# Attention walk rebuilt around paired transposes: new placement of scores, chunks, projections, layernorm steps and exponential flushes

A Trainium2 kernel in raw Bass, reviewed for correctness before it was run.

## The reference

~~~python
import numpy as np
import jax
import jax.numpy as jnp
def _softmax(x, axis=-1):
    return jax.nn.softmax(x, axis=axis)
def _gelu(x):
    return jax.nn.gelu(x, approximate=True)
def _silu(x):
    return jax.nn.silu(x)
def _sigmoid(x):
    return jax.nn.sigmoid(x)
def _layernorm(x, axis=-1, eps=1e-05):
    m = jnp.mean(x, axis=axis, keepdims=True)
    v = jnp.var(x, axis=axis, keepdims=True)
    return (x - m) / jnp.sqrt(v + eps)
def _scatter_add(tgt, idx, src, axis=0):
    return tgt.at[idx].add(src)
def _segment_sum(src, seg, n):
    return jax.ops.segment_sum(src, seg, n)
kernel_name = 'mk_adaln_d1_jaxref_r8_d33931'
def setup_inputs(seed: int=0):
    np.random.seed(seed)
    _w = jnp.asarray
    def _L0_attn_setup():
        import jax, jax.numpy as jnp
        import numpy as np
        B, S, HID = (1, 512, 256)
        NH, NKV, D = (16, 4, 128)
        QPG = NH // NKV
        GROUP = (QPG + 2) * D
        TOTAL = NKV * GROUP
        key = jax.random.key(seed)
        k0, k1, k2 = jax.random.split(key, 3)
        x = jax.random.normal(k0, (B, S, HID), dtype=jnp.float32)
        weight_qkv = jax.random.normal(k1, (TOTAL, HID), dtype=jnp.float32) * 0.02
        weight_proj = jax.random.normal(k2, (HID, NH * D), dtype=jnp.float32) * 0.02
        return {'x': x, 'weight_qkv': weight_qkv, 'weight_proj': weight_proj}
    _L0_attn_in = _L0_attn_setup()
    def _L0_ffn_setup():
        import jax, jax.numpy as jnp
        import numpy as np
        HIDDEN = 256
        INTER = 1024
        SCALE = 64.0
        def fwht(x):
            orig_shape = x.shape
            n = orig_shape[-1]
            x = x.reshape(-1, n)
            h = 1
            while h < n:
                x = x.reshape(-1, n // (2 * h), 2, h)
                a, b = (x[:, :, 0, :], x[:, :, 1, :])
                x = jnp.stack([a + b, a - b], axis=2).reshape(-1, n)
                h *= 2
            return (x / jnp.sqrt(jnp.asarray(n, x.dtype))).reshape(orig_shape)
        key = jax.random.key(seed)
        ks = jax.random.split(key, 8)
        inp = jax.random.normal(ks[0], (4, 256, HIDDEN), dtype=jnp.float32)
        SU_ug = jnp.where(jax.random.bernoulli(ks[1], 0.5, (HIDDEN,)), 1.0, -1.0).astype(jnp.float32)
        SU_dp = jnp.where(jax.random.bernoulli(ks[2], 0.5, (INTER,)), 1.0, -1.0).astype(jnp.float32)
        Wscale_ug = jax.random.uniform(ks[3], (2 * INTER,), jnp.float32, 0.5, 1.5)
        Wscale_dp = jax.random.uniform(ks[4], (HIDDEN,), jnp.float32, 0.5, 1.5)
        W_up = jax.random.normal(ks[5], (INTER, HIDDEN), dtype=jnp.float32) * 0.02
        W_gate = jax.random.normal(ks[6], (INTER, HIDDEN), dtype=jnp.float32) * 0.02
        W_down = jax.random.normal(ks[7], (HIDDEN, INTER), dtype=jnp.float32) * 0.02
        return {'input': inp, 'SU_ug': SU_ug, 'SU_dp': SU_dp, 'Wscale_ug': Wscale_ug, 'Wscale_dp': Wscale_dp, 'W_up': W_up, 'W_gate': W_gate, 'W_down': W_down}
    _L0_ffn_in = _L0_ffn_setup()
    _L0_c = _w((lambda *s: np.random.randn(*s).astype(np.float32) * 0.05)(2, 256))
    _L0_wmod = _w((lambda *s: np.random.randn(*s).astype(np.float32) * 0.05)(256, 6 * 256) * 256 ** (-0.5))
    _d = {'L0_attn_x': _L0_attn_in['x'], 'L0_attn_weight_qkv': _L0_attn_in['weight_qkv'], 'L0_attn_weight_proj': _L0_attn_in['weight_proj'], 'L0_ffn_SU_ug': _L0_ffn_in['SU_ug'], 'L0_ffn_SU_dp': _L0_ffn_in['SU_dp'], 'L0_ffn_Wscale_ug': _L0_ffn_in['Wscale_ug'], 'L0_ffn_Wscale_dp': _L0_ffn_in['Wscale_dp'], 'L0_ffn_W_up': _L0_ffn_in['W_up'], 'L0_ffn_W_gate': _L0_ffn_in['W_gate'], 'L0_ffn_W_down': _L0_ffn_in['W_down'], 'L0_c': _L0_c, 'L0_wmod': _L0_wmod}
    _x0 = _d['L0_attn_x']
    _d['L0_attn_x'] = jax.random.normal(jax.random.fold_in(jax.random.key(seed), 1), (2, 1024, 256), dtype=_x0.dtype)
    del _x0
    return _d
def reference(L0_attn_x, L0_attn_weight_qkv, L0_attn_weight_proj, L0_ffn_SU_ug, L0_ffn_SU_dp, L0_ffn_Wscale_ug, L0_ffn_Wscale_dp, L0_ffn_W_up, L0_ffn_W_gate, L0_ffn_W_down, L0_c, L0_wmod):
    def _L0_attn_ref(x, weight_qkv, weight_proj):
        import jax, jax.numpy as jnp
        import numpy as np
        B, S, HID = (1, 512, 256)
        NH, NKV, D = (16, 4, 128)
        QPG = NH // NKV
        GROUP = (QPG + 2) * D
        TOTAL = NKV * GROUP
        b, s, _ = x.shape
        qkv = jnp.einsum('bsh,ph->bsp', x, weight_qkv).reshape(b, s, NKV, GROUP)
        q = qkv[..., :QPG * D].reshape(b, s, NKV, QPG, D)
        k = qkv[..., QPG * D:(QPG + 1) * D]
        v = qkv[..., (QPG + 1) * D:]
        scale = 1.0 / jnp.sqrt(jnp.float32(D))
        scores = jnp.einsum('bsgqd,btgd->bgqst', q, k) * scale
        causal = jnp.tril(jnp.ones((s, s), dtype=bool))
        scores = jnp.where(causal, scores, jnp.finfo(scores.dtype).min)
        attn = jax.nn.softmax(scores, axis=-1)
        out = jnp.einsum('bgqst,btgd->bsgqd', attn, v)
        out = out.reshape(b, s, NH * D)
        return jnp.einsum('bse,he->bsh', out, weight_proj)
    def _L0_ffn_ref(input, SU_ug, SU_dp, Wscale_ug, Wscale_dp, W_up, W_gate, W_down):
        import jax, jax.numpy as jnp
        import numpy as np
        HIDDEN = 256
        INTER = 1024
        SCALE = 64.0
        def fwht(x):
            orig_shape = x.shape
            n = orig_shape[-1]
            x = x.reshape(-1, n)
            h = 1
            while h < n:
                x = x.reshape(-1, n // (2 * h), 2, h)
                a, b = (x[:, :, 0, :], x[:, :, 1, :])
                x = jnp.stack([a + b, a - b], axis=2).reshape(-1, n)
                h *= 2
            return (x / jnp.sqrt(jnp.asarray(n, x.dtype))).reshape(orig_shape)
        n = SU_ug.shape[0]
        x = input.reshape(-1, n)
        x = fwht(x * SU_ug) / SCALE
        x_up = x @ W_up.T * (Wscale_ug[:INTER] * SCALE)
        x_gate = x @ W_gate.T * (Wscale_ug[INTER:] * SCALE)
        x = jax.nn.silu(x_gate) * x_up
        x = fwht(x * SU_dp) / SCALE
        x = x @ W_down.T * (Wscale_dp * SCALE)
        return x.reshape(input.shape)
    x = L0_attn_x
    mod = (_silu(L0_c) @ L0_wmod).reshape(L0_c.shape[0], 6, 1, -1)
    sa, ca, ga, sb, cb, gb = (mod[:, 0], mod[:, 1], mod[:, 2], mod[:, 3], mod[:, 4], mod[:, 5])
    ga = (2 * (ga >= 0) - 1) * jnp.maximum(jnp.abs(ga), 0.25)
    gb = (2 * (gb >= 0) - 1) * jnp.maximum(jnp.abs(gb), 0.25)
    h = _layernorm(x, axis=-1) * (1 + ca) + sa
    x = x + ga * _L0_attn_ref(h, L0_attn_weight_qkv, L0_attn_weight_proj)
    h = _layernorm(x, axis=-1) * (1 + cb) + sb
    x = x + gb * _L0_ffn_ref(h, L0_ffn_SU_ug, L0_ffn_SU_dp, L0_ffn_Wscale_ug, L0_ffn_Wscale_dp, L0_ffn_W_up, L0_ffn_W_gate, L0_ffn_W_down)
    return x
_drawn_inputs = setup_inputs
def setup_inputs(seed=0):
    import zlib
    import numpy as np
    out = dict(_drawn_inputs(seed))
    spreads = {}
    factors = {}
    for name, (base, spread) in spreads.items():
        noise = np.random.default_rng([zlib.crc32(name.encode()), seed]).standard_normal(out[name].shape)
        drawn = base * np.exp(spread * noise) if base else spread * noise
        out[name] = jnp.asarray(drawn.astype(out[name].dtype))
    for name, factor in factors.items():
        out[name] = (out[name] * factor).astype(out[name].dtype)
    return out
~~~

## The kernel before

This version passed the check below.

Parts that the change does not touch are left out, as marked.

~~~python
import numpy as np
import concourse.bass as bass
from concourse import mybir
from contextlib import ExitStack
F32 = mybir.dt.float32
F32R = mybir.dt.float32r
ALU = mybir.AluOpType
ACT = mybir.ActivationFunctionType
AX = mybir.AxisListType
P = 128
B, SEQ, HID = 2, 1024, 256
NKV, QPG, D = 4, 4, 128
INTER = 1024
KH = HID // P
NT = SEQ // P
NM = INTER // P
CH = 512
CT = CH // P
NC_B = SEQ // CH
LP = 2
QB = 32
NQ = P // QB
WIDE = SEQ + P
WHOLE = 1
NP = NT // LP
GW = (QPG + 1) * D
GV = 2 * D
NV = NT // 2
SCALE = float(D) ** -0.5
EPS = 1e-5
MASKED = -1e30
TURNS = B * NKV
NW = NT // 2
WINDOWS = [(NT - 1 - p, p) for p in range(NW)]
HEAD = 3
UNITS = []
for big, small in WINDOWS:
    UNITS += [(big, j) for j in range(HEAD)] + [(small, j) for j in range(small + 1)] + [(big, j) for j in range(HEAD, big + 1)]
NU = len(UNITS)
LAST = {i: max(n for n, u in enumerate(UNITS) if u[0] == i) for i in range(NT)}
SCORED = [i for pair in WINDOWS for i in pair]
FINISHED = [i for big, small in WINDOWS for i in (small, big)]
SA, CA, GA, SB, CB, GB = range(6)
QS = [[("q", h, half) for h in range(QPG)] for half in range(2)]
VS = [("v", 0, n) for n in range(NV)]
CHUNKS_FIRST = [("k", 0, 0)] + QS[0] + [("k", 0, 1)] + QS[1] + VS
CHUNKS_EVEN = [("k", 0, 0), ("k", 0, 1)] + QS[1] + VS + QS[0]
CHUNKS_ODD = [("k", 0, 0), ("k", 0, 1)] + QS[1] + QS[0]
LAG = 2
def chunks(t):
    if t % 2:
        return CHUNKS_ODD
    return CHUNKS_EVEN if t else CHUNKS_FIRST
def window(i):
    return min(i, NT - 1 - i)
CHUNKS_AT = [(4, 4, 3, 3), (3, 3, 2, 2)]
def walk():
    def scores(t, i):
        return [(t, "S", i, h) for h in range(QPG)]
    s7 = scores(0, NT - 1)
    out = [(0, "C", 0, 0), (0, "C", 1, 0), (0, "C", 2, 0), (0, "L0", 0, 0), (0, "C", 3, 0), (0, "L0", 1, 0), (0, "LH0", 0, 0),
           (0, "C", 4, 0), (0, "M", 0, 0), (0, "G", 0, 0)]
    for k in range(4):
        out += [(0, "C", 5 + k, 0), (0, "GA", k, 0)]
    out += [(0, "C", 9, 0), (0, "WM", 0, 0), (0, "WP", 0, 0), (0, "C", 10, 0)] + s7[:2]
    out += [(0, "C", 11, 0)] + s7[2:] + [(0, "C", 12, 0), (0, "C", 13, 0)]
    for t in range(TURNS):
        s0, s6 = scores(t, 0), scores(t, NT - 2)
        rest = [(t - 1, "Y", i, 0) for i in WINDOWS[-1][::-1]] if t else []
        out += [(t, "VS", 0, 0)] + s0[3 if t else 0:] + rest[:1] + ([s6[0]] if t else []) + rest[1:]
        out += [(t, "WP", 0, 0)] if t else []
        behind, due = [], []
        def value():
            n = behind.pop(0)
            out.append((t, "V", n, 0))
            if due and due[0][0] == 1:
                out.append((t, "Y", due.pop(0)[1], 0))
            for row in due:
                row[0] -= 1
            if n == LAST[UNITS[n][0]]:
                due.append([3 if n >= NU - 3 else 2, UNITS[n][0]])
        for p, pair in enumerate(WINDOWS):
            units = [n for n, u in enumerate(UNITS) if u[0] in pair]
            fill = [[] for _ in units]
            if p + 1 < NW:
                for k, item in enumerate([item for i in WINDOWS[p + 1] for item in scores(t, i)][p == 0 and t > 0:]):
                    fill[k + (p == 0) * (1 if not t else (k > 1) + (k > 2))].append(item)
            elif t + 1 < TURNS:
                left = [(t + 1, "C", c, 0) for c in range(len(chunks(t + 1)))]
                for k, many in enumerate(CHUNKS_AT[(t + 1) % 2]):
                    fill[k] += left[:many]
                    del left[:many]
                for h, item in enumerate(scores(t + 1, NT - 1) + scores(t + 1, 0)[:1]):
                    fill[len(CHUNKS_AT[0]) + h].append(item)
                fill[1].append((t + 1, "WM", 0, 0))
            if p == 1:
                for k, what in ((0, "LF"), (3, "LN"), (5, "L"), (6, "LH"), (7, "LL")):
                    fill[k].append((t, what, 0, 0))
            if p == 2 and t + 1 < TURNS:
                fill[3].append((t, "W", 0, 0))
            if p == 3 and t == 1:
                for k in range(5):
                    fill[k + 3].append((t, "GB", k, 0))
            if t + 1 == TURNS and p < 3:
                fill[(6, 4, 4)[p]].append((t, "B", p, 0))
            if t + 1 == TURNS and p == 3:
                fill[5].append((t, "H", 0, 0))
            for n, extra in zip(units, fill):
                transposes = [item for item in extra if item[1] == "L"]
                extra = [item for item in extra if item[1] != "L"]
                out += extra[:1] + [(t, "T", n, 0)] + extra[1:]
                behind.append(n)
                if len(behind) > LAG:
                    value()
                out += transposes
        while behind:
            if len(behind) == LAG and t + 1 < TURNS:
                value()
                out += scores(t + 1, 0)[1:3]
            value()
        assert [i for _, i in due] == list(WINDOWS[-1][::-1])
    for n, i in enumerate(WINDOWS[-1][::-1]):
        out += [(TURNS - 1, "Y", i, 0), (TURNS - 1, "P", n, 0)]
    return out
WALK = walk()
TURNED = [(t, what, k) for t, what, n, _ in WALK for k in {"T": (n,), "L": (0,)}.get(what, ())]
PIECES = [0, 1, 4, 5, 2, 3]
FIRST = [("G", 0), ("P", 2), ("R", 0), ("G", 1), ("P", 3), ("R", 1), ("G", 2), ("R", 2), ("D", 0), ("P", 4), ("G", 3), ("R", 3),
         ("D", 1), ("P", 5), ("D", 2), ("G", 4), ("R", 4), ("D", 3), ("L", 0), ("G", 5), ("R", 5), ("D", 4), ("L", 1),
         ("G", 6), ("R", 6), ("D", 5), ("L", 2), ("G", 7), ("R", 7), ("L", 3), ("D", 6)]
def halves(i, h):
    n = i * P + (h + 1) * QB if i != WHOLE else (i + 1) * P
    return (2, n // 2) if n > CH else (1, n)
def build(nc, x_in, wqkv, wv, wproj, wmod, c_cols, wug, wdn, su_ug, su_dp, ws_ug, ws_dp, ident_in, mask_in, had_in, out):
    ctx = ExitStack()
    with ctx:
        def sb(name, shape, dt=F32):
            return ctx.enter_context(nc.sbuf_tensor(name, shape, dt))
        def sem(name):
            return ctx.enter_context(nc.semaphore(name))
        x = sb("x", [P, B * NT, HID])
        h_hi = sb("h_hi", [P, KH, B * SEQ], F32R)
        h_lo = sb("h_lo", [P, KH, B * SEQ], F32R)
        q_hi = sb("q_hi", [P, QPG, SEQ], F32R)
        q_lo = sb("q_lo", [P, QPG, SEQ], F32R)
        q_first = sb("q_first", [P, NQ, QPG, QB])
        k_first = sb("k_first", [P, P])
        k_hi = sb("k_hi", [P, SEQ], F32R)
        k_lo = sb("k_lo", [P, SEQ], F32R)
        v_hi = sb("v_hi", [P, NT, D], F32R)
        v_lo = sb("v_lo", [P, NT, D], F32R)
        prob = sb("prob", [P, 2, QPG, SEQ + P])
        pt_hi = sb("pt_hi", [P, 3, CH], F32R)
        pt_lo = sb("pt_lo", [P, 3, CH], F32R)
        o_hi = sb("o_hi", [P, 2, CH], F32R)
        o_lo = sb("o_lo", [P, 2, CH], F32R)
        wv_raw = sb("wv_raw", [P, KH, GV])
        w_raw = sb("w_raw", [P, KH, GW])
        w_hi = sb("w_hi", [P, KH, GW], F32R)
        w_lo = sb("w_lo", [P, KH, GW], F32R)
        wp_raw = sb("wp_raw", [P, QPG, HID])
        wp_hi = sb("wp_hi", [P, QPG, HID], F32R)
        wp_lo = sb("wp_lo", [P, QPG, HID], F32R)
        raw_down = sb("raw_down", [P, NM * HID])
        sum_dn, dif_dn = (sb(name, [P, 2, KH, HID])[:, :, :, :] for name in ("sum_down", "dif_down"))
        had_r = [sb(f"had_r{n}", [P, P], F32R)[:, :] for n in range(2)]
        ga_row = sb("ga_row", [P, B, HID])
        gb_row = sb("gb_row", [P, B, HID])
        ws_row = sb("ws_row", [P, HID])
        cols = sb("cols", [P, 6, KH, B])
        ident = sb("ident", [P, P])
        mask_f = sb("mask_f", [P, SEQ + P - QB])
        nmax = sb("nmax", [P, 4, QPG])
        rsum = sb("rsum", [P, 4, QPG])
        rinv = sb("rinv", [P, 4, QPG])
        xhat0 = sb("xhat", [P, LP, HID])
        h320 = sb("h32", [P, KH, LP * P])
        stats = sb("stats", [P, 2, LP, 6])
        mv = sb("mv", [P, 2, LP, 2])
        vare = sb("vare", [P, 2, LP])
        rstd = sb("rstd", [P, 2, LP])
# ... lines 182 to 189 left out
        def part(start, *shape):
            size = int(np.prod(shape))
            names = "abcd"[:len(shape)]
            return flat[:, start:start + size].rearrange(
                f"p ({' '.join(names)}) -> p {' '.join(names)}", **dict(zip(names, shape)))
        wv_split = sb("wv_split", [P, 2, KH, GV], F32R)
        wv_hi, wv_lo = wv_split[:, 0, :, :], wv_split[:, 1, :, :]
        v_raw = raw_down[:, :].rearrange("p (g j d) -> p g j d", g=2, j=NT)
        xhat = [xhat0, part(0, LP, HID)]
        h32 = [h320, part(512, KH, LP * P)]
# ... lines 200 to 219 left out
        psum = [ctx.enter_context(nc.psum_tensor(f"ps{n}", [P, 2 * CH], F32)) for n in range(4)]
        S = [psum[0], psum[1]]
        T = [psum[2][:, 0:CH], psum[2][:, CH:2 * CH]]
        X = [psum[3][:, 0:CH], psum[3][:, CH:2 * CH]]
        O = [X[(window(i) + (i < CT)) % 2] for i in range(NT)]
# ... lines 225 to 242 left out
        LN_SLOTS = [2, 1, 1]
# ... lines 244 to 260 left out
        PER_PE = {qkv_done: 12, s_done: 32, t_done: NU, pv_done: NU, y_done: NT}
        PER_ACT = {qkv_hi: 10, first_s: 1 + QPG, v_raw_s: 2, v_hi_s: 2, exp_done: 32, pth_done: NU, oh_done: NT}
        PER_DVE = {qkv_lo: 10, v_lo_s: 2, max_done: 32, ptl_done: NU, ol_done: NT, add_done: NT}
        PER_POOL = {prob_done: 32, rinv_done: 32}
        per = {s.name: n for d in (PER_PE, PER_ACT, PER_DVE, PER_POOL) for s, n in d.items()}
        def this(s, t, k):
            return (t + 1) * per[s.name] + k
        def multiplied(t, c):
            return this(qkv_done, t, c) + t % 2 * 2
        def bank_number(t, c):
            return (c if t == 0 else c - len(chunks(t))) % 4
        def bank(t, c):
            if t == 0 and c >= 8:
# ... lines 274 to 276 left out
        def nth(t, c):
            return len([x for x in chunks(t)[:c] if (x[0] == "v") == (chunks(t)[c][0] == "v")]) + 1
        def ring(t, what, n=0):
            return T[TURNED.index((t, what, n)) % 2]
# ... lines 281 to 288 left out
        def evicted(t, c):
            s = v_raw_s if chunks(t)[c][0] == "v" else qkv_lo
            return s, this(s, t, nth(t, c))
        def scored(i, h):
            return SCORED.index(i) * QPG + h + 1
        def place(i):
            return window(i) % 2 * 2 + (i < CT)
        def row(i, h, start=0, stop=None):
            at = WIDE - (i + 1) * P if i >= CT else 0
            return prob[:, window(i) % 2, h, at + start:at + (halves(i, h)[0] * halves(i, h)[1] if stop is None else stop)]
# ... lines 299 to 316 left out
        def ln_step(r, b, g, slot):
            if r == 1:
                return b * NKV + g, b * -NT + g * LP + NT, b * -1 + 1, b
            n = g * LN_SLOTS[r] + slot
            return n, r // 2 * NT + n * LP, r // 2, r // 2
        def sum_slot(piece):
            return piece - 4 if piece > 3 else 2 + piece % 2
        def halves_of(piece):
            return raw_sum[sum_slot(piece)], raw[piece][:, 1, :]
        W = [[S[1][:, 0:CH], S[1][:, CH:2 * CH]] if n == 1 else T for n in range(len(PIECES))]
        def g_slot(m, first=False):
            return 2 if m == NM - 1 else m % 3 if first else m % 2
        def ln_bank(r, b, g, slot):
            if r == 1:
# ... lines 331 to 334 left out
        def _(sp):
# ... lines 336 to 353 left out
            sp.dma_start(mask_f[:, :], mask_in).then_inc(small_s, 16)
            for t in range(TURNS):
                sp.wait_ge(wp_ready, t + 1)
                sp.dma_start(wp_raw[:, :, :],
                             wproj[t % NKV, :, :].rearrange("p (h n) -> p h n", h=QPG)).then_inc(wpraw_s, 16)
                if t == 0:
                    load_x(2)
                    load_x(3)
                if t + 1 < TURNS:
                    sp.wait_ge(w_ready, t + 1)
                    sp.dma_start(w_raw[:, :, :],
                                 wqkv[(t + 1) % NKV, :, :].rearrange("p (k n) -> p k n", k=KH)).then_inc(wraw_s, 16)
                if t % 2 and t + 1 < TURNS:
                    sp.wait_ge(wv_ready, (t + 1) // 2)
                    sp.dma_start(wv_raw[:, :, :], wv[(t + 1) // 2 % 2, :, :].rearrange("p (k n) -> p k n", k=KH)).then_inc(wvraw_s, 16)
            sp.wait_ge(v_lo_s, this(v_lo_s, TURNS - 1, 2))
            sp.dma_start(raw_down[:, :], wdn).then_inc(raw_s[4], 16)
            sp.dma_start(raw[0], wug[0, :, :].rearrange("p (k n) -> p k n", k=KH)).then_inc(raw_s[0], 16)
            sp.wait_ge(t_done, this(t_done, TURNS - 1, LAST[WINDOWS[2][0]] + 1))
            sp.dma_start(had_f, had_in.rearrange("p (a n) -> p a n", a=2)).then_inc(had_s, 16)
            for n in range(1, 4):
                done = [m for m, (i, j) in enumerate(UNITS) if window(i) % 2 == n // 2]
                sp.wait_ge(t_done, this(t_done, TURNS - 1, done[-1] + 1))
                sp.dma_start(raw[n], wug[n, :, :].rearrange("p (k n) -> p k n", k=KH)).then_inc(raw_s[n], 16)
            with sp.Fori(0, B * NC_B) as c:
# ... lines 379 to 385 left out
        def _(pool):
            g_ = nc.gpsimd
            for s, n in PER_POOL.items():
                pool.sem_inc(s, n)
            pool.sem_inc(wp_ready, 1)
# ... lines 391 to 403 left out
            def split_wv(t):
                pool.wait_ge(wvraw_s, (t // 2 + 1) * 16)
                if t:
                    pool.wait_ge(qkv_done, multiplied(t - 1, len(chunks(t - 1))))
                g_.tensor_scalar(wv_hi, wv_raw[:, :, :], 1.0, 1.0, ALU.mult, ALU.mult).then_inc(wv_hi_s, 1)
                pool.wait_ge(wv_hi_s, t // 2 + 1)
                g_.tensor_tensor(wv_lo, wv_raw[:, :, :], wv_hi.bitcast(F32), ALU.subtract).then_inc(wv_ready, 1)
            for r, slots in enumerate(LN_SLOTS):
                if r:
                    pool.sem_inc(ln[r]["lo"], slots)
# ... lines 414 to 418 left out
            def butterfly(stage):
# ... lines 420 to 424 left out
                else:
                    pool.wait_ge(fly_s, 1)
                    for one, z in enumerate((sum_dn, dif_dn)):
                        g_.tensor_tensor(w[:, 0, :, one, :], z[:, 0, :, :], z[:, 1, :, :], ALU.add)
                        last = g_.tensor_tensor(w[:, 1, :, one, :], z[:, 0, :, :], z[:, 1, :, :], ALU.subtract)
# ... lines 430 to 439 left out
            def first_high():
                pool.wait_ge(last_fly_s, 1)
                for k, z in enumerate(halves_of(PIECES[0])):
                    last = g_.tensor_scalar(raw_hi[0][:, k, :], z, 1.0, 1.0, ALU.mult, ALU.mult)
                last.then_inc(rhi_s, 1)
            def raw_low_part(n):
                pool.wait_ge(rhi_s, n + 1)
                for k, z in enumerate(halves_of(PIECES[n])):
                    last = g_.tensor_tensor(raw_lo[n][:, k, :], z, raw_hi[n][:, k, :].bitcast(F32), ALU.subtract)
                last.then_inc(rlo_s, 1)
# ... lines 450 to 461 left out
            def normalise(t, i, h):
# ... lines 463 to 468 left out
                if i != WHOLE and i < CT and h < NQ - 1:
                    g_.memset(prob[:, window(i) % 2, h, i * P + (h + 1) * QB:(i + 1) * P], 0.0)
                g_.tensor_scalar(row(i, h), row(i, h), rinv[:, at, h:h + 1], 1.0, ALU.mult, ALU.mult).then_inc(prob_done, 1)
            for t, what, n, h in WALK:
                if what == "G":
# ... lines 474 to 476 left out
                    last.then_inc(zero_s, 1)
                if what == "LF":
                    ln_rstd(1, t // NKV, t % NKV, 0)
                if what == "S":
                    normalise(t, n, h)
                if what == "LL":
                    ln_low(1, t // NKV, t % NKV, 0)
                if what == "W":
                    pool.wait_ge(wraw_s, (t + 2) * 16)
                    pool.wait_ge(qkv_done, multiplied(t, len(chunks(t))))
                    split_w()
                    pool.wait_ge(w_hi_s, t + 1)
# ... lines 489 to 497 left out
                if what == "B" and n == 2:
                    last_butterfly(PIECES[0])
                    first_high()
                if what == "WM":
                    scale_wp(t)
                if what == "WP":
                    split_wp(t)
            raw_low_part(0)
# ... lines 506 to 521 left out
        def _(act):
            a_ = nc.scalar
            for s, n in PER_ACT.items():
                act.sem_inc(s, n)
            for r, slots in enumerate(LN_SLOTS):
                act.sem_inc(ln[r]["h32"], slots)
                act.sem_inc(ln[r]["hi"], slots)
# ... lines 529 to 555 left out
            def chunk(t, c):
                what, h, half = chunks(t)[c]
                act.wait_ge(qkv_done, multiplied(t, c + 1))
                span = slice(half * CH, (half + 1) * CH)
                if what == "v":
                    if half == 0:
                        act.wait_ge(v_lo_s, this(v_lo_s, t, 0))
                    a_.activation(v_raw[:, :, 2 * half:2 * half + 2, :],
                                  bank(t, c).rearrange("p (j g d) -> p g j d", j=2, g=2), ACT.Copy).then_inc(v_raw_s, 1)
                elif what == "k":
                    if half == 0:
                        a_.activation(k_first[:, :], bank(t, c)[:, 0:P], ACT.Copy).then_inc(first_s, 1)
                    a_.activation(k_hi[:, span], bank(t, c), ACT.Copy).then_inc(qkv_hi, 1)
                else:
                    if half == 0:
                        a_.activation(q_first[:, :, h, :], by_squares(bank(t, c)[:, 0:P]), ACT.Copy, scale=SCALE).then_inc(first_s, 1)
                    a_.activation(query_chunk(q_hi, h, half), by_squares(bank(t, c)), ACT.Copy, scale=SCALE).then_inc(qkv_hi, 1)
            def weights_high(n):
                piece = PIECES[n]
                for k in range(KH):
                    act.wait_ge(fmm_s, n * KH + k + 1)
                    if piece < 4:
                        a_.activation(wu_hi[:, k, piece * CH:(piece + 1) * CH], W[n][k], ACT.Identity,
                                      scale=su_u[:, k:k + 1]).then_inc(fhi_s, 1)
                    else:
                        for one in range(2):
                            m = 2 * (piece - 4) + one
                            last = a_.activation(wd_hi[k][:, m, :], W[n][k][:, one * HID:(one + 1) * HID],
                                                 ACT.Identity, scale=su_d[:, 4 * k + m:4 * k + m + 1])
                        last.then_inc(fhi_s, 1)
            def raw_high(n, only=None):
                act.wait_ge(last_fly_s, n + 1)
                if n == 1:
                    act.wait_ge(s_done, this(s_done, TURNS - 1, 32))
                if n == 4:
                    act.wait_ge(fmm_s, KH)
                for k, z in enumerate(halves_of(PIECES[n])):
                    if only in (None, k):
                        last = a_.activation(raw_hi[n][:, k, :], z, ACT.Copy)
                if only != 0:
                    last.then_inc(rhi_s, 1)
            waiting = []
            def exps():
                while waiting:
                    t, i, h = waiting.pop(0)
                    nb, w = halves(i, h)
                    act.wait_ge(max_done, this(max_done, t, scored(i, h)))
                    a_.activation(row(i, h).rearrange("p (a n) -> p a n", a=nb),
                                  score_banks(i, h).rearrange("p (a n) -> p a n", a=nb)[:, :, 0:w],
                                  ACT.Exp, bias=nmax[:, place(i), h:h + 1], scale=-1.0,
                                  accum_out=rsum[:, place(i), h:h + 1]).then_inc(exp_done, 1)
            for t, what, n, h in WALK:
                if what == "C":
                    if t == 0:
                        exps()
                    chunk(t, n)
                    exps()
                if what == "L0":
                    ln_modulate(0, 0, 1, n)
                if what == "VS":
                    exps()
                    v_high(t)
                if what == "L":
                    exps()
                    ln_modulate(1, t // NKV, t % NKV, 0)
                if what == "S":
                    exps()
                    waiting.append((t, n, h))
                if what == "T":
                    act.wait_ge(t_done, this(t_done, t, n + 1))
                    a_.activation(pt_hi[:, n % 3, :], ring(t, "T", n), ACT.Copy).then_inc(pth_done, 1)
                    if n != NU - 1:
                        exps()
                    if t == TURNS - 1 and n in (NU - 4, NU - 3):
                        raw_high(1, n - NU + 4)
                if what == "H":
                    act.wait_ge(had_s, 16)
                    for a in range(2):
                        last = a_.activation(had_r[a], had_f[:, a, :], ACT.Copy)
                    last.then_inc(consts, 1)
                if what == "P":
                    weights_high(n)
                    if n == 0:
                        raw_high(3)
                if what == "V" and n == LAST[UNITS[n][0]]:
                    i = UNITS[n][0]
                    act.wait_ge(pv_done, this(pv_done, t, n + 1))
                    a_.activation(by_head(o_hi[:, out_slot(i), :]), head_order(O[i]), ACT.Copy).then_inc(oh_done, 1)
                    if t == TURNS - 1 and n == NU - 1:
                        raw_high(2)
            act.wait_ge(small_s, 5 * 16)
            a_.activation(sc[:, 1, :, :], sc[:, 0, :, :], ACT.Silu)
            def gate(c, m):
                act.wait_ge(g32_s, c * NM + m + 1)
                act.wait_ge(gu_s, c * NM + m + 1)
                a_.activation(silu[:, m % 2, :], S[m % 2][:, 0:CH], ACT.Silu,
                              scale=ws_u[:, NM + m:NM + m + 1]).then_inc(silu_s, 1)
            def gated_high(m):
                act.wait_ge(g32_s, m + 3)
                a_.activation(g_hi[:, g_slot(m, True), :], g32[:, m % 2, :], ACT.Copy).then_inc(ghi_s, 1)
            for what, n in FIRST:
                if what == "P":
                    weights_high(n)
                if what == "G":
                    gate(0, n)
                if what == "R":
                    gated_high(n)
                    if n < 2:
                        raw_high(n + 4)
                if what == "L":
                    ln_modulate(2, 0, n, 0)
            with act.Fori(1, B * NC_B) as c:
                for m in range(NM):
                    gate(c, m)
        @block.vector
        def _(dve):
            v_ = nc.vector
            for s, n in PER_DVE.items():
                dve.sem_inc(s, n)
            dve.sem_inc(ln[0]["lo"], LN_SLOTS[0])
            dve.sem_inc(g32_s, 2)
            dve.sem_inc(scaled_s, KH)
            count = [0]
            def link(ins):
                count[0] += 1
                ins.then_inc(dve_self, 1)
                dve.wait_ge(dve_self, count[0])
            dve.wait_ge(silu_e, 1)
            link(v_.tensor_scalar(sc[:, 2, :, :], sc[:, 1, :, :], 1.0, None, ALU.add))
            link(v_.reciprocal(sc[:, 3, :, :], sc[:, 2, :, :]))
            link(v_.tensor_tensor(sc[:, 1, :, :], sc[:, 0, :, :], sc[:, 3, :, :], ALU.mult))
            v_.tensor_copy(scb[:, :, :, :], sc[:, 1, :, :].unsqueeze(3).to_broadcast([P, KH, B, P])).then_inc(silu_c, 1)
# ... lines 688 to 770 left out
            def chunk(t, c):
                what, h, half = chunks(t)[c]
                span = slice(half * CH, (half + 1) * CH)
                dve.wait_ge(qkv_hi, this(qkv_hi, t, nth(t, c)))
# ... lines 775 to 799 left out
            for t, what, n, h in WALK:
                if what == "C" and chunks(t)[n][0] != "v":
                    chunk(t, n)
                if what == "P":
# ... lines 804 to 810 left out
                if what == "GA":
                    gates(n)
                if what == "GB":
                    gate_down(n)
                if what == "VS":
                    v_low(t)
                if what == "LF":
                    dve.wait_ge(x_in_s[2], (B - 1) * NC_B * 16)
                    dve.wait_ge(add_done, this(add_done, t, 0))
                    ln_front(1, t // NKV, t % NKV, 0)
                if what == "LN":
                    ln_normalise(1, t // NKV, t % NKV, 0)
                if what == "LH":
                    ln_high(1, t // NKV, t % NKV, 0)
                if what == "S":
                    nb, w = halves(n, h)
                    dve.wait_ge(s_done, this(s_done, t, scored(n, h)))
                    scores = score_banks(n, h).rearrange("p (a n) -> p a n", a=nb)[:, :, 0:w]
                    stop = SEQ if n != WHOLE else SEQ + P - (h + 1) * QB
                    late = mask_f[:, stop - nb * w:stop].rearrange("p (a n) -> p a n", a=nb)
                    v_.tensor_tensor_reduce(scores, scores, late, -1.0, 3.0e38, ALU.add, ALU.min,
                                            nmax[:, place(n), h:h + 1]).then_inc(max_done, 1)
                if what == "T":
                    dve.wait_ge(pth_done, this(pth_done, t, n + 1))
                    v_.tensor_tensor(pt_lo[:, n % 3, :], ring(t, "T", n), pt_hi[:, n % 3, :].bitcast(F32),
                                     ALU.subtract).then_inc(ptl_done, 1)
                if what == "V" and n == LAST[UNITS[n][0]]:
                    i = UNITS[n][0]
                    dve.wait_ge(oh_done, this(oh_done, t, FINISHED.index(i) + 1))
                    v_.tensor_tensor(by_head(o_lo[:, out_slot(i), :]), head_order(O[i]), by_head(o_hi[:, out_slot(i), :].bitcast(F32)),
                                     ALU.subtract).then_inc(ol_done, 1)
                if what == "Y":
                    dve.wait_ge(y_done, this(y_done, t, FINISHED.index(n) + 1))
                    tile = x[:, t // NKV * NT + n, :]
                    v_.tensor_tensor(tile, O[n][:, 0:HID], tile, ALU.add).then_inc(add_done, 1)
            def gated(c, m):
# ... lines 847 to 849 left out
            def gated_high(c, m):
                dve.wait_ge(g32_s, c * NM + m + 3)
                v_.tensor_copy(g_hi[:, g_slot(m), :], g32[:, m % 2, :]).then_inc(ghi_s, 1)
            def gated_low(c, m, first=False):
                dve.wait_ge(ghi_s, c * NM + m + 1)
                v_.tensor_tensor(g_lo[:, g_slot(m, first), :], g32[:, m % 2, :], g_hi[:, g_slot(m, first), :].bitcast(F32),
                                 ALU.subtract).then_inc(g_ok, 1)
            def product(c, m):
# ... lines 858 to 898 left out
        def _(pe):
            mm, tr = nc.tensor.matmul, nc.tensor.transpose
            for s, n in PER_PE.items():
                pe.sem_inc(s, n)
            def three(dst, w_h, w_l, r_h, r_l, start, stop):
                mm(dst, w_h, r_h, start=start, stop=False)
                mm(dst, w_h, r_l, start=False, stop=False)
                return mm(dst, w_l, r_h, start=False, stop=stop)
            for r, slots in enumerate(LN_SLOTS):
                pe.sem_inc(ln[r]["tr"], slots)
            def modulation(dst, v):
# ... lines 910 to 914 left out
            def ln_transpose(r, b, g, slot):
                n = ln_step(r, b, g, slot)[0]
                if r == 0:
                    pe.wait_ge(ln[r]["h32"], n + 1)
                elif r == 2 and n > 0:
                    pe.wait_ge(ln[r]["h32"], n)
                pe.wait_ge(ln[r]["xhat"], n + 1)
# ... lines 922 to 934 left out
            def modulations():
                pe.wait_ge(wmod_s[1], 16)
                pe.wait_ge(ln[0]["h32"], LN_SLOTS[0] + NP)
                for v in (SB, CB):
                    modulation(T[1][:, v * KH * B:(v + 1) * KH * B], v)
                for v, dst in ((GA, X[0]), (GB, X[1])):
                    for b in range(B):
                        for a in range(KH):
# ... lines 943 to 945 left out
            def chunk(t, c):
                what, h, half = chunks(t)[c]
                if t == c == 0:
                    pe.wait_ge(w_key_s, 1)
                if c == (0 if t else 1):
                    pe.wait_ge(w_ready, t + 1)
                if t and c < 4:
                    pe.wait_ge(exp_done, this(exp_done, t - 1, scored(WINDOWS[-1][1], (0, 2, 1, 3)[bank_number(t, c)])))
                if c == 0 and t == NKV:
                    pe.wait_ge(ln[1]["lo"], LN_SLOTS[1] + NKV)
                if t == 0 and c in (0, 5):
                    pe.wait_ge(ln[0]["hi" if c == 0 else "lo"], LN_SLOTS[0] + (4 if c else 2))
                if t == 0 and c in (8, 9):
                    pe.wait_ge(mods_read, 1)
                elif c >= 4:
                    pe.wait_ge(*evicted(t, c - (2 if t == 0 and c > 9 else 4)))
                if what == "v":
# ... lines 963 to 986 left out
            def weights(n):
                if n == 0:
                    pe.wait_ge(ptl_done, (TURNS + 1) * NU)
                    pe.wait_ge(consts, 1)
                if n == 1:
                    pe.wait_ge(exp_done, this(exp_done, TURNS - 1, 32))
                pe.wait_ge(rlo_s, n + 1)
                if n > 1:
# ... lines 995 to 999 left out
            for t, what, n, h in WALK:
# ... lines 1001 to 1009 left out
                if what == "S":
                    e = scored(n, h)
                    if e <= 2 and t:
                        last = len(chunks(t))
                        for c in (last - 4, last - 3) if e == 1 else (last - 2, last - 1):
                            pe.wait_ge(*evicted(t, c))
                    elif e <= QPG and not t:
                        pe.wait_ge(*evicted(t, 9))
                    if e > 2:
# ... lines 1019 to 1037 left out
                if what == "T":
                    i, j = UNITS[n]
                    if t == n == 0:
                        pe.wait_ge(zero_s, 1)
                    pe.wait_ge(*ring_free(t, "T", n))
                    for q in range(QPG):
                        if j == 0:
                            pe.wait_ge(prob_done, this(prob_done, t, scored(i, q)))
                        last = tr(ring(t, "T", n)[:, q * P:(q + 1) * P], row(i, q, j * P, (j + 1) * P), ident[:, :])
                    last.then_inc(t_done, 1)
                if what == "V":
                    i, j = UNITS[n]
                    p = window(i)
                    if j == 0 and t == p == 0:
                        pe.wait_ge(*evicted(t, len(chunks(t)) - (2 if i >= CT else 1)))
                    elif j == 0 and i >= CT:
                        pe.wait_ge(add_done, this(add_done, t, 2 * p - 1))
                    elif j == 0:
                        pe.wait_ge(add_done, this(add_done, t, 2 * p))
                    if n == 0:
                        pe.wait_ge(v_lo_s, this(v_lo_s, t, 1))
                    if i == NT - 1 and j == CT:
                        pe.wait_ge(v_lo_s, this(v_lo_s, t, 2))
                    pe.wait_ge(pth_done, this(pth_done, t, n + 1))
# ... lines 1062 to 1077 left out
            def gate_up(c, m):
# ... lines 1079 to 1086 left out
                last.then_inc(gu_s, 1)
            def down(c, m, first=False):
                if m == 0:
                    pe.wait_ge(scaled_s, (c + 1) * KH)
                pe.wait_ge(g_ok, c * NM + m + 1)
                for tile in range(CT):
                    at = slice(tile * P, (tile + 1) * P)
                    last = three(X[tile // 2][:, tile % 2 * HID:(tile % 2 + 1) * HID],
                                 g_hi[:, g_slot(m, first), at], g_lo[:, g_slot(m, first), at],
                                 wd_hi[m // 4][:, m % 4, :], wd_lo[m // 4][:, m % 4, :], m == 0 and tile % 2 == 0, m == NM - 1 and tile % 2 == 1)
                    if m == NM - 1 and tile % 2:
                        last.then_inc(dn_s, 1)
            for what, n in FIRST:
                if what == "P":
                    weights(n)
                if what == "G":
                    if n == 0:
                        pe.wait_ge(ln[1]["lo"], TURNS + LN_SLOTS[1])
                    if n == 1:
                        pe.wait_ge(wf_ok, KH * 2)
# ... lines 1107 to 1113 left out
                if what == "L":
                    if n == 0:
                        pe.wait_ge(wf_ok, KH * len(PIECES))
                    ln_transpose(2, 0, n, 0)
            with pe.Fori(1, B * NC_B) as c:
# ... lines 1119 to 1128 left out
def kernel(**inputs):
    import concourse.bacc as bacc
    from concourse.bass_utils import run_bass_kernel_spmd
    def get(name):
        return np.asarray(inputs[name])
    x = np.ascontiguousarray(get("L0_attn_x").reshape(B * NT, P, HID))
    w = get("L0_attn_weight_qkv").reshape(NKV, GW + D, KH, P)
    wv = w[:, GW:].reshape(NKV // 2, GV, KH, P).transpose(0, 3, 2, 1).reshape(NKV // 2, P, KH * GV)
# ... lines 1137 to 1143 left out
    had = np.array([[1.0]])
    while len(had) < P:
        had = np.block([[had, had], [had, -had]])
    had = np.concatenate([had / n ** 0.5 for n in (HID, INTER)], axis=1).astype(np.float32)
# ... lines 1148 to 1159 left out
    for name, a in arrays.items():
        a = np.ascontiguousarray(a)
        feed[f"in_{name}"] = a
        args.append(nc.dram_tensor(f"in_{name}", a.shape, mybir.dt.from_np(a.dtype), kind="ExternalInput").ap())
    args.append(nc.dram_tensor("out_y", (B * NT, P, HID), F32, kind="ExternalOutput").ap())
# ... lines 1165 to 1168 left out
~~~

## The change

The attention schedule handles its 36 transpose/value units per turn in pairs: two transposes, filler work, then the two value products. Scores, next-turn projection chunks, layernorm steps and weight splits go to explicit unit positions. The tail of the last turn stays a one-by-one pipeline so that the feed-forward weight preparation can overlap it. Of the two transposes of a pair, ScalarE runs pending exponentials only after the second, so both PSUM evictions of a pair come back to back.

~~~diff
--- before.py
+++ after.py
@@ -52,74 +52,74 @@
         return CHUNKS_ODD
     return CHUNKS_EVEN if t else CHUNKS_FIRST
 def window(i):
     return min(i, NT - 1 - i)
-CHUNKS_AT = [(4, 4, 3, 3), (3, 3, 2, 2)]
+CHUNKS_AT = [(3, 3, 3, 3, 2), (2, 2, 2, 2, 2)]
+def alone(t, n):
+    return t == TURNS - 1 and n > LAST[WINDOWS[2][0]] + 1
 def walk():
     def scores(t, i):
         return [(t, "S", i, h) for h in range(QPG)]
     s7 = scores(0, NT - 1)
     out = [(0, "C", 0, 0), (0, "C", 1, 0), (0, "C", 2, 0), (0, "L0", 0, 0), (0, "C", 3, 0), (0, "L0", 1, 0), (0, "LH0", 0, 0),
            (0, "C", 4, 0), (0, "M", 0, 0), (0, "G", 0, 0)]
     for k in range(4):
         out += [(0, "C", 5 + k, 0), (0, "GA", k, 0)]
-    out += [(0, "C", 9, 0), (0, "WM", 0, 0), (0, "WP", 0, 0), (0, "C", 10, 0)] + s7[:2]
+    out += [(0, "C", 9, 0), (0, "WM", 0, 0), (0, "C", 10, 0)] + s7[:2]
     out += [(0, "C", 11, 0)] + s7[2:] + [(0, "C", 12, 0), (0, "C", 13, 0)]
     for t in range(TURNS):
         s0, s6 = scores(t, 0), scores(t, NT - 2)
-        rest = [(t - 1, "Y", i, 0) for i in WINDOWS[-1][::-1]] if t else []
-        out += [(t, "VS", 0, 0)] + s0[3 if t else 0:] + rest[:1] + ([s6[0]] if t else []) + rest[1:]
-        out += [(t, "WP", 0, 0)] if t else []
-        behind, due = [], []
-        def value():
-            n = behind.pop(0)
-            out.append((t, "V", n, 0))
-            if due and due[0][0] == 1:
-                out.append((t, "Y", due.pop(0)[1], 0))
-            for row in due:
-                row[0] -= 1
-            if n == LAST[UNITS[n][0]]:
-                due.append([3 if n >= NU - 3 else 2, UNITS[n][0]])
-        for p, pair in enumerate(WINDOWS):
-            units = [n for n, u in enumerate(UNITS) if u[0] in pair]
-            fill = [[] for _ in units]
-            if p + 1 < NW:
-                for k, item in enumerate([item for i in WINDOWS[p + 1] for item in scores(t, i)][p == 0 and t > 0:]):
-                    fill[k + (p == 0) * (1 if not t else (k > 1) + (k > 2))].append(item)
-            elif t + 1 < TURNS:
-                left = [(t + 1, "C", c, 0) for c in range(len(chunks(t + 1)))]
-                for k, many in enumerate(CHUNKS_AT[(t + 1) % 2]):
-                    fill[k] += left[:many]
-                    del left[:many]
-                for h, item in enumerate(scores(t + 1, NT - 1) + scores(t + 1, 0)[:1]):
-                    fill[len(CHUNKS_AT[0]) + h].append(item)
-                fill[1].append((t + 1, "WM", 0, 0))
-            if p == 1:
-                for k, what in ((0, "LF"), (3, "LN"), (5, "L"), (6, "LH"), (7, "LL")):
-                    fill[k].append((t, what, 0, 0))
-            if p == 2 and t + 1 < TURNS:
-                fill[3].append((t, "W", 0, 0))
-            if p == 3 and t == 1:
-                for k in range(5):
-                    fill[k + 3].append((t, "GB", k, 0))
-            if t + 1 == TURNS and p < 3:
-                fill[(6, 4, 4)[p]].append((t, "B", p, 0))
-            if t + 1 == TURNS and p == 3:
-                fill[5].append((t, "H", 0, 0))
-            for n, extra in zip(units, fill):
-                transposes = [item for item in extra if item[1] == "L"]
-                extra = [item for item in extra if item[1] != "L"]
-                out += extra[:1] + [(t, "T", n, 0)] + extra[1:]
-                behind.append(n)
-                if len(behind) > LAG:
-                    value()
-                out += transposes
-        while behind:
-            if len(behind) == LAG and t + 1 < TURNS:
-                value()
-                out += scores(t + 1, 0)[1:3]
-            value()
-        assert [i for _, i in due] == list(WINDOWS[-1][::-1])
+        if t:
+            out += [(t - 1, "Y", WINDOWS[-1][1], 0)] + s0 + [(t, "VS", 0, 0), (t - 1, "Y", WINDOWS[-1][0], 0), (t, "WP", 0, 0)]
+        else:
+            out += s0 + [(t, "VS", 0, 0)]
+        ahead, between, behind = ([[] for _ in range(NU // 2)] for _ in range(3))
+        def put(places, items):
+            for n, item in zip(places, items):
+                (between if n % 2 else ahead)[n // 2].append(item)
+        put([0, 1, 3, 5] if t else [1, 2, 3, 4], s6)
+        put([6, 7, 8, 9] if t else [5, 6, 7, 8], scores(t, 1))
+        put([9, 10, 11, 13], scores(t, 5))
+        put([14, 15, 16, 17], scores(t, 2))
+        put([18, 19, 21, 22], scores(t, 4))
+        put([23, 24, 25, 25], scores(t, 3))
+        put([9, 12, 15, 17], [(t, what, 0, 0) for what in ("LF", "LN", "LH", "LL")])
+        behind[7].append((t, "L", 0, 0))
+        if t == 0:
+            put([3], [(t, "WP", 0, 0)])
+        if t + 1 < TURNS:
+            put([21], [(t, "W", 0, 0)])
+            left = [(t + 1, "C", c, 0) for c in range(len(chunks(t + 1)))]
+            for k, many in enumerate(CHUNKS_AT[(t + 1) % 2]):
+                put([27 + k] * many, left)
+                del left[:many]
+            put([28], [(t + 1, "WM", 0, 0)])
+            put([32, 33, 34, 35], scores(t + 1, NT - 1))
+            if t == 1:
+                put(range(30, 35), [(t, "GB", k, 0) for k in range(5)])
+        else:
+            put([6, 13, 22], [(t, "B", k, 0) for k in range(3)])
+        due = []
+        for g in range(NU // 2):
+            if alone(t, 2 * g):
+                continue
+            if 2 * g + 1 < NU - 1 and not (t + 1 == TURNS and g == 12):
+                between[g] += [(t, "Y", row, 0) for row in due]
+                due = []
+            due += [UNITS[n][0] for n in (2 * g, 2 * g + 1) if n == LAST[UNITS[n][0]]]
+            out += ahead[g] + [(t, "T", 2 * g, 0), (t, "T", 2 * g + 1, 0)] + between[g]
+            if alone(t, 2 * g + 2):
+                break
+            out += [(t, "V", 2 * g, 0), (t, "V", 2 * g + 1, 0)] + behind[g]
+        if t + 1 == TURNS:
+            first = LAST[WINDOWS[2][0]] + 2
+            for n in range(first, NU):
+                out += [(t, "T", n, 0)] + ([(t, "H", 0, 0)] if n == 32 else []) + [(t, "V", n - 2, 0)]
+                if n - 2 == LAST[WINDOWS[2][0]]:
+                    due = [(t, "Y", WINDOWS[2][0], 0)]
+                elif n == first + 2:
+                    out += due
+            out += [(t, "V", NU - 2, 0), (t, "V", NU - 1, 0)]
     for n, i in enumerate(WINDOWS[-1][::-1]):
         out += [(TURNS - 1, "Y", i, 0), (TURNS - 1, "P", n, 0)]
     return out
 WALK = walk()
@@ -623,9 +623,9 @@
                     waiting.append((t, n, h))
                 if what == "T":
                     act.wait_ge(t_done, this(t_done, t, n + 1))
                     a_.activation(pt_hi[:, n % 3, :], ring(t, "T", n), ACT.Copy).then_inc(pth_done, 1)
-                    if n != NU - 1:
+                    if n % 2 or alone(t, n):
                         exps()
                     if t == TURNS - 1 and n in (NU - 4, NU - 3):
                         raw_high(1, n - NU + 4)
                 if what == "H":
~~~

## The check

The check is the build for the chip, then a run in the instruction-level simulator with its race detector on. The run must end, and the outputs must be finite and agree with the reference within bounds. The ways it can end:

A. it passes
B. a data race: two accesses to the same memory (SBUF, PSUM or DRAM) that nothing orders, a PSUM bank conflict among them
C. a semaphore race: a wait that different increments can meet, or an increment or clear that is not ordered with a wait and can change what the wait sees
D. deadlock or hang: instructions wait on each other for ever, whether the build finds the cycle, the simulator stops, or the run times out
E. NaN or inf turns up in an output or on the way
F. wrong values: finite, but they differ from the reference by more than the check allows
G. a read of memory that was never written or still holds another tile's data, or an access out of bounds
H. the build refuses the kernel: no space, an operand or instruction that the hardware rules do not allow, or a check of the builder such as low-precision accumulation
I. the chip stops the program with an error

## The review, before the run

The arithmetic does not change. Only the `WALK` order and the `exps()` points do, so the risks are deadlock and hazards that were covered by program order.

**Counters.** Score order must match `SCORED` = 7,0,6,1,5,2,4,3. Row 7 comes from the previous turn (positions 32–35) and row 0 from the turn start. The remaining `put` positions are non-decreasing, with four per row. T and V ascend, including the last-turn tail (T28 V26 … T35 V33 V34 V35). The Y order is 0,7,1,6,2,5,3,4, equal to `FINISHED`. In the last turn Y2 lands in `between[13]` and Y5 after V28. Chunks total 14 or 10, as needed.

**`pt_hi`/`pt_lo`, three slots.** ACT waits only on `t_done`, so V(n-3) must precede T(n) on PE. T(2g) follows V(2g-1). T(2g+1) needs V(2g-2), which is in the earlier pair. T28 needs V25 and T29 needs V26; both hold. 36 % 3 = 0, so the turn boundary also holds.

**T banks.** `ring` and `ring_free` index `TURNED`, so the alternation follows the new order. L takes T14's bank, and T17 must wait for L's reader, which is earlier in the walk.

**`prob`, two window slots.** PE order protects these. S(5,0) at position 9 sits in `between[4]`, after T8. S(4,0) at 18 follows T17. Next-turn row 7 at 32 follows T26, and next-turn row 6 follows T35. `nmax`, `rsum` and `rinv` get the same ordering.

**X banks.** Outside window 0 of the first turn, the first V of each row waits on `add_done`, and the matching Y comes earlier each time:
- Y0 (g=2) before V9, and Y7 (g=5) before V12.
- Y1 (g=7) before V18, and Y6 (g=9) before V21.
- Y2 (g=12, or 13 in the last turn) before V27.
- Y5 (g=14, or after V28) before V30.
- Y3 and Y4 of the previous turn before V0 and V3.

For `o_hi`, each Y also precedes the V that next refills its slot.

**Fewer flushes: `if n % 2 or alone(t, n)`.** A T with j == 0 needs its row's four exponentials issued on ACT before ACT blocks on that T. The tightest cases are:
- T9 needs row 6 (position 5, flushed by S(1,0)).
- T12 needs S(1,3), flushed by S(5,0).
- T21 needs S(2,3), flushed by S(4,0).
- T27 needs S(4,3), flushed after T23.
- T30 needs S(3,3), which stays pending across T26 but is flushed after T27.

The chunks that wait on row 3's `exp_done` follow T27. S(7,3) is flushed by the next turn's S(0,0), and S(0,3) by VS.

**Place of least trust: LH against L.** `put([9, 12, 15, 17], …)` puts LH in `between[7]`, while L is in `behind[7]`, so DVE reaches `ln_high` before PE reaches the transposes that feed it. DVE should block there for ACT's `h32`. On PE, before L, stand S(2,1), Y1, V14, V15 and the ring wait on T14. These need DVE's S(5,3) maximum (through its exponential), V13's `o_lo` and the T14/T15 subtractions, all ahead of LH. V14 and V15 have j = 3 and 4, so they take no `add_done` wait. ACT's flush before L needs S(2,1)'s maximum, placed before LH in the same list. DVE's Y1 comes after LH and is first needed by V18. This is a stall, not a cycle.

**Weights and V.** WP(0) at position 3 precedes Y0, and no SP load before Y0 depends on it. WP(t) follows Y4(t-1). VS now follows the row-0 scores but still comes after ACT's V35 wait and before V0. W at 21 precedes the chunks at 27.

**Last turn.** H moves after T32 and so after the first half of `raw_high(1)`. That half needs `last_fly_s`, hence `raw[1]`, whose load needs only T26. It does not need H. The B positions are unchanged.

**Not visible.** The bodies of `ring_free`, `ln_high` and `v_high` are omitted. Their semaphores look order-independent.

Chances: A 86, B 4, C 1, D 6, E 0.5, F 1.5, G 0.5, H 0.5, I 0.

Forecast: A

## The result

The version passed the check. It also gave the right result on a Trainium2 chip.

## An earlier try

An earlier version of this change deadlocked:

~~~text
DeadlockException: Deadlock detected!
simulate(): machine quiescent with 66 timeline(s) still parked — deadlock:
  core 0 I-109: parked on SemWait { wait: SyncWait { sync_type: semaphore, id: 172, ant_name: Some("transposed"), wait_mode: sem_ge_imm, wait_value: Some(324), wait_reg: None }, receive_overhead_ns: 0 }
  core 0 I-11702: parked on DeviceAcquire { device: Engine { engine: PE, component: WAIT_STAGE }, role: OTHER, parts: DeviceParts { mask: 65535, mode: 0 } }
  core 0 I-11702: parked on SemWait { wait: SyncWait { sync_type: semaphore, id: 177, ant_name: Some("o_lo_done"), wait_mode: sem_ge_imm, wait_value: Some(70), wait_reg: None }, receive_overhead_ns: 29 }
  core 0 I-11703: parked on DeviceAcquire { device: Engine { engine: PE, component: WAIT_STAGE }, role: OTHER, parts: DeviceParts { mask: 65535, mode: 0 } }
  core 0 I-11704: parked on DeviceAcquire { device: Engine { engine: PE, component: WAIT_STAGE }, role: OTHER, parts: DeviceParts { mask: 65535, mode: 0 } }
  core 0 I-11705: parked on DeviceAcquire { device: Engine { engine: PE, component: WAIT_STAGE }, role: OTHER, parts: DeviceParts { mask: 65535, mode: 0 } }
[cut]
~~~

From that version to this one:

~~~diff
--- before.py
+++ after.py
@@ -102,19 +102,18 @@
         for g in range(NU // 2):
             if alone(t, 2 * g):
                 continue
             if 2 * g + 1 < NU - 1 and not (t + 1 == TURNS and g == 12):
                 between[g] += [(t, "Y", row, 0) for row in due]
                 due = []
             due += [UNITS[n][0] for n in (2 * g, 2 * g + 1) if n == LAST[UNITS[n][0]]]
             out += ahead[g] + [(t, "T", 2 * g, 0), (t, "T", 2 * g + 1, 0)] + between[g]
             if alone(t, 2 * g + 2):
-                out += [(t, "Y", row, 0) for row in due[:1]]
                 break
             out += [(t, "V", 2 * g, 0), (t, "V", 2 * g + 1, 0)] + behind[g]
         if t + 1 == TURNS:
             first = LAST[WINDOWS[2][0]] + 2
             for n in range(first, NU):
                 out += [(t, "T", n, 0)] + ([(t, "H", 0, 0)] if n == 32 else []) + [(t, "V", n - 2, 0)]
                 if n - 2 == LAST[WINDOWS[2][0]]:
                     due = [(t, "Y", WINDOWS[2][0], 0)]
                 elif n == first + 2:
~~~

## Which parts matter

Each of these was run through the same check:

- the change without its part at lines 65 to 65 (from `out += [(0, "C", 9, 0), (0, "WM", 0, 0), (0, "WP", 0, 0), (0, "C", 10,`) of the kernel before: failed with a data race ("RaceCondition: Single-core race (core 0) / READ(wp_raw) without proper synchronization with prior op WRITE(wp_raw) that updates wp_raw_loaded to 32, but this READ only waited on wp_raw_loaded >= 16. The prior op is SDMA packets on HWDGE queue of SP (qSPDynamicHW) engines 0,1,2,3,4,5,6,7,8,9,10,11,12,13,14,15 (#13 on engine 0). / Prior Instruction I-70 :  SP DMACopy wait:S[wp_ready]>=2 out=[dt.float32@wp_raw_set:[[1024, 128], [1, 1024]]] in=[dt.float32@in_wproj_set+131072:[[1024, 128], [1, 1024]]] queue=qSPDynamicHW mode=Copy oob_is_err=True cce_op=AluOpT")
- the change without its part at lines 69 to 121 (from `rest = [(t - 1, "Y", i, 0) for i in WINDOWS[-1][::-1]] if t else []`) of the kernel before: was refused by the build ("IndexError: list index out of range /   line 127, in <module>: WALK = walk() /   line 96, in walk: fill[len(CHUNKS_AT[0]) + h].append(item)")

## Why

**Projection Y after the last value product of its row.** Each `Y` on PE needs that row's `o_lo`, which DVE writes under `V` when `n == LAST[UNITS[n][0]]`. The paired loop appends to `due` after it has filled `between[g]`. A row finished in pair g therefore gets its `Y` in pair g+1 at the earliest, behind both V's of pair g.

The last turn leaves the paired loop after T26 and T27, before V26, and V26 is the last product of row 5. The tail sets `due` only when `n - 2 == LAST[WINDOWS[2][0]]`, after V26, and emits it after V28.

The earlier try decides this place. Its extra line `out += [(t, "Y", row, 0) for row in due[:1]]` put an extra Y5 after T27, besides the one that the tail still emits after V28. On PE the order was then T26, T27, Y2, Y5, T28, V26. The waiter Y5 stands ahead of V26. The `o_lo` it needs comes from DVE under V26, behind ACT's `o_hi`, which waits for PE's V26.

The numbers match: `o_lo_done` at 70 is 8·8 + 6, and `FINISHED.index(5) + 1` is 6. The wait on `transposed` at 324 is 8·36 + 36, which fits SP waiting for the last transpose. It is a consequence, not the cause.

**Projection Y before its X bank is used again.** Outside window 0 of the first turn, the first V of a row waits on `add_done`: `2 * p - 1` for the big row, `2 * p` for the small one. V27 needs 5, which is Y2 in `between[13]` in the last turn. V30 needs 6, which is Y5 after V28. A `Y` placed behind the V that waits for it would deadlock (not run).

**`wp_raw`.** WP(0) moved from the prologue to position 3. With the prologue entry kept, WP(0) runs twice. That run failed with a race: the load for the next turn, held by `wp_ready` >= 2, wrote `wp_raw` while a read had waited only for `wp_raw_loaded >= 16`. By the visible counts, the first WP(0) takes `wp_ready` to 2 and frees that load, and the second WP(0) still reads the buffer (`split_wp` is left out).

**`CHUNKS_AT`.** The five-entry rows fit only the new walk. In the old one, `fill[len(CHUNKS_AT[0]) + h]` reaches index 9 in a list of nine, which is the `IndexError` shown.

**`pt_hi` and `pt_lo`.** With three slots, V(n-3) must precede T(n) on PE. T(2g+1) needs V(2g-2), in the earlier pair. T28 needs V25 and T29 needs V26, and both come first.

**`prob`.** S(5,0) at position 9 falls in `between[4]`, after T8, the last read of window 0. At position 8 it would precede T8 on PE. ACT would still run its exponential only at the flush after T9, behind ACT's wait on `t_done` for T8, so that wait and not the position would keep it off row 7's columns (not run).

**LH ahead of L.** DVE reaches `ln_high` before PE issues L. `between[7]` holds S(2,1), then LH, then Y1. ACT flushes before L and needs the S(2,1) maximum, which DVE has already issued. If LH were put before S(2,1), ACT would wait for DVE's maximum while DVE waited for ACT's layernorm output (not run; it assumes `ln_high` waits on that output, in lines left out).

**Flush rule.** With `if n % 2 or alone(t, n)`, S(3,3) stays pending across T26 and is flushed after T27, before T30 needs it.

**Not settled.** No run isolates the flush rule, the LH order or the `prob` positions. `ring_free`, `split_wp` and `ln_high` are left out, so those arguments rest on the visible lines and on the pass.

## On a chip

The version also gave the right result on a Trainium2 chip, so no known gap remains for that run. A single run does not cover other timings. The Trainium skill's page on PSUM says that two engines meeting in one bank and quadrant raise an error and can corrupt data, so bank ordering must come from semaphores and not from luck; for PE's return to a T bank that ordering lies in `ring_free`, which is left out.

## The review in hindsight

The forecast was right. The step that decided it was placing every Y against the value products in the new walk, the last turn included: "Y5 (g=14, or after V28) before V30." The earlier try had an extra Y5 ahead of V26.

There is a small real flaw. The review states only the upper bound, that each Y comes before the V that reuses its bank. It never says as a check that each Y comes after the last V of its own row, though "after V28" implies it for row 5. The lower bound is what deadlocked before.

The place it named as least trusted, LH against L, was worked out correctly: the S(2,1) maximum stands before LH in the same list. The WP move was examined only for its position. The sharper point is that WP must not appear twice in a turn, which the leave-out run showed for turn 0.

## What to carry to other kernels

When one list drives several engines in order, check each moved item on both sides: after the item that produces its input and before the item that waits for its result, or, where it stands otherwise, as LH does ahead of L, that the wait is a stall, not a cycle. Do this again where a regular loop is left early for a special tail, since an item carried over there can land ahead of its producer, as the earlier try's extra Y5 did. When an item that signals a buffer free is moved, check that its old entry is gone, because the first one can release the next load while the second still reads the buffer.
